# A change to a kernel

A Trainium2 kernel in Tile for eight cores. Each change is traced through the code before it is run; then its result is given, and at the end why.

## The inputs

From the reference program:

~~~python
kernel_name = 'mk_xattn_ffn_d1_seqx_r2_58cb96'
~~~

The reference program's inputs, by name, type and shape, before any split over the cores:

~~~text
x: bfloat16 [2, 2048, 512]
ctx_768: bfloat16 [2, 77, 384]
L0_xattn_Wq: bfloat16 [512, 512]
L0_xattn_bq: bfloat16 [512]
L0_xattn_Wk: bfloat16 [384, 512]
L0_xattn_bk: bfloat16 [512]
L0_xattn_Wv: bfloat16 [384, 512]
L0_xattn_bv: bfloat16 [512]
L0_xattn_Wo: bfloat16 [512, 512]
L0_xattn_bo: bfloat16 [512]
L0_ffn_U1: bfloat16 [512, 128]
L0_ffn_V1: bfloat16 [128, 2048]
L0_ffn_b1: bfloat16 [2048]
L0_ffn_U2: bfloat16 [2048, 128]
L0_ffn_V2: bfloat16 [128, 512]
L0_ffn_b2: bfloat16 [512]
~~~

## The kernel

This version passes the check below.

~~~python
import concourse.tile as tile
import concourse.bass as bass
from concourse import mybir
from concourse.libnrt import PhysicalAddress, logical_to_physical_core_id
from concourse.kernels.custom_comms.operand import get_peer_info
BF = mybir.dt.bfloat16
F32 = mybir.dt.float32
ACT = mybir.ActivationFunctionType
OP = mybir.AluOpType
ENG = mybir.EngineType
NT = 4
H, D, NKV = 16, 32, 77
C, CKV, R, FF = 512, 384, 128, 2048
SCALE = D ** -0.5
def input_shard_spec():
    return {
        "x": ("core_a", ("core_b", "hbm"), None),
        "ctx_768": ("core_a", None, None),
    }
def kernel(tc, ins, outs):
    nc = tc.nc
    out = outs[0][:, :, :].flatten_outer_dims()
    x_d = ins["x"][:, :, :].flatten_outer_dims()
    ctx_d = ins["ctx_768"][:, :, :].flatten_outer_dims()
    W = {k: ins["L0_xattn_" + k] for k in ("Wq", "bq", "Wk", "bk", "Wv", "bv", "Wo", "bo")}
    W.update({k: ins["L0_ffn_" + k] for k in ("U1", "V1", "b1", "U2", "V2", "b2")})
    with (
        tc.sbuf_pool(name="const", bufs=1) as cp,
        tc.sbuf_pool(name="work", bufs=2) as wp,
        tc.psum_pool(name="ps", bufs=2) as ps_s,
        tc.psum_pool(name="pm", bufs=4) as ps_m,
    ):
        recv = [cp.tile([128, 8, C], BF, name=f"recv{t}") for t in range(NT)]
        osb = [cp.tile([128, C], BF, name=f"osb{t}") for t in range(NT)]
        with tc.collective(replica_groups=[list(range(8))],
                           shared_outs=[recv[t][:] for t in range(NT)], sems=NT) as cc:
            body(tc, nc, cp, wp, ps_s, ps_m, x_d, ctx_d, W, osb)
            send(tc, nc, cc, recv, osb, out)
def send(tc, nc, cc, recv, osb, out):
    for arm in tc.SwitchCoreId([ENG.Pool, ENG.SP], n=512):
        rank = arm.logical % 8
        dst = PhysicalAddress.from_phys(
            logical_to_physical_core_id(arm.logical - rank, arm.node_id_4), node_id=arm.node_id_4)
        if rank == 0:
            cc.wait_entry_barrier(synchronizes=[recv[0][:]])
            for t in range(NT):
                nc.sync.dma_start(out=out[t * 128:(t + 1) * 128, :], in_=osb[t][:])
                cc.wait_inc(cc.sems[t], 16 * 3 + 8 * 4, acquire=[recv[t][:]])
                nc.sync.dma_start(
                    out=out.rearrange("(r t p) c -> t p r c", r=8, p=128)[t, :, 1:8, :],
                    in_=recv[t][:, 1:8, :])
        else:
            info = get_peer_info(arm.pa, dst)
            for t in range(NT):
                cc.remote_dma(recv[t][:, rank, :], osb[t][:], remote_sem=cc.sems[t],
                              pid=dst.pnc, routing_id=dst.rid, dma_engine_mask=info.peer_dma_mask)
def body(tc, nc, cp, wp, ps_s, ps_m, x_d, ctx_d, W, osb):
    x = [cp.tile([128, C], BF, name=f"x{t}") for t in range(NT)]
    ctx = cp.tile([NKV, CKV], BF, name="ctx")
    wk = cp.tile([128, 3, C], BF, name="wk")
    wv = cp.tile([128, 3, C], BF, name="wv")
    wq = cp.tile([128, 4, C], BF, name="wq")
    wo = cp.tile([128, 4, C], BF, name="wo")
    u1 = cp.tile([128, 4, R], BF, name="u1")
    v1 = cp.tile([128, FF], BF, name="v1")
    u2 = cp.tile([128, 16, R], BF, name="u2")
    v2 = cp.tile([128, C], BF, name="v2")
    brow = cp.tile([24, 128], BF, name="brow")
    bvb = cp.tile([NKV, C], BF, name="bvb")
    bob = cp.tile([128, C], BF, name="bob")
    b2b = cp.tile([128, C], BF, name="b2b")
    zero = cp.tile([128, 512], BF, name="zero")
    nc.vector.memset(zero[:], 0.0)
    def kxc(w):
        return W[w][:, :].rearrange("(k p) c -> p k c", p=128)
    nc.sync.dma_start(out=x[0][:], in_=x_d[0:128, :])
    nc.scalar.dma_start(out=ctx[:], in_=ctx_d)
    nc.sync.dma_start(out=wq[:], in_=kxc("Wq"))
    nc.scalar.dma_start(out=brow[0:4, :], in_=W["bq"][:].rearrange("(r c) -> r c", c=128))
    nc.scalar.dma_start(out=brow[4:8, :], in_=W["bk"][:].rearrange("(r c) -> r c", c=128))
    nc.scalar.dma_start(out=brow[8:24, :], in_=W["b1"][:].rearrange("(r c) -> r c", c=128))
    nc.sync.dma_start(out=x[1][:], in_=x_d[128:256, :])
    nc.sync.dma_start(out=wk[:], in_=kxc("Wk"))
    nc.sync.dma_start(out=x[2][:], in_=x_d[256:384, :])
    nc.sync.dma_start(out=x[3][:], in_=x_d[384:512, :])
    nc.sync.dma_start(out=wv[:], in_=kxc("Wv"))
    nc.sync.dma_start(out=bvb[:], in_=W["bv"][:].partition_broadcast(NKV))
    nc.sync.dma_start(out=bob[:], in_=W["bo"][:].partition_broadcast(128))
    nc.sync.dma_start(out=wo[:], in_=kxc("Wo"))
    nc.sync.dma_start(out=u1[:], in_=kxc("U1"))
    nc.sync.dma_start(out=v1[:], in_=W["V1"][:, :])
    nc.sync.dma_start(out=u2[:], in_=kxc("U2"))
    nc.sync.dma_start(out=v2[:], in_=W["V2"][:, :])
    nc.sync.dma_start(out=b2b[:], in_=W["b2"][:].partition_broadcast(128))
    ident = cp.tile([128, 128], BF, name="ident")
    nc.gpsimd.memset(ident[:], 0.0)
    nc.gpsimd.affine_select(out=ident[:], in_=ident[:], compare_op=OP.not_equal, fill=1.0, base=0,
                            pattern=[[-1, 128]], channel_multiplier=1)
    mhalf = cp.tile([128, 1], F32, name="mhalf")
    nc.gpsimd.memset(mhalf[:], -0.5)
    onec = cp.tile([128, 128], BF, name="onec")
    nc.gpsimd.memset(onec[:], 1.0 / C)
    vaug = cp.tile([NKV, H, D + 1], BF, name="vaug")
    nc.gpsimd.memset(vaug[:, :, D:D + 1], 1.0)
    warm = cp.tile([128, 1], F32, name="warm")
    nc.scalar.activation(warm[:], zero[:, 0:1], ACT.Exp)
    def mm_tile(shape, dt=F32):
        return ps_m.tile(shape, dt, name="mm", tag="mm")
    def s_tile(shape):
        return ps_s.tile(shape, F32, name="s", tag="s")
    def warmup(n):
        pz = s_tile([128, 2, 512])
        for _ in range(n):
            nc.tensor.matmul(pz[:, 0, :], zero[:, 0:128], zero[:], start=True, stop=True)
    def small(name, n=1):
        return wp.tile([128, n], F32, name=name, tag=name, bufs=8)
    def stats(src):
        st, mv, ve, rs = small("st", 6), small("mv", 2), small("ve"), small("rs")
        nc.vector.bn_stats(st[:], src)
        nc.vector.bn_aggr(mv[:], st[:])
        nc.gpsimd.tensor_scalar_add(ve[:], mv[:, 1:2], 1e-5)
        nc.gpsimd.tensor_tensor(rs[:], ve[:], mhalf[:], OP.pow)
        return mv, rs
    def transpose4(src):
        pt = mm_tile([128, 4, 128], BF)
        for k in range(4):
            nc.tensor.transpose(pt[:, k, :], src[:, k * 128:(k + 1) * 128], ident[:])
        return pt
    S = [dict() for _ in range(NT)]
    def sb(t, name, shape, dt=BF):
        S[t][name] = cp.tile(shape, dt, name=f"{name}{t}")
        return S[t][name]
    def a_stats(t):
        S[t]["ln"] = stats(x[t][:])
    def a_norm(t, eng):
        mv, rs = S[t]["ln"]
        xn = sb(t, "xn", [128, C])
        eng.tensor_scalar(xn[:], x[t][:], mv[:, 0:1], rs[:], OP.subtract, OP.mult)
    def a_tr(t):
        pt = transpose4(S[t]["xn"])
        xT = sb(t, "xT", [128, 4, 128])
        if t == 0:
            nc.vector.tensor_copy(xT[:], pt[:])
        else:
            nc.scalar.copy(xT[:], pt[:])
    def res_add(t):
        xb = sb(t, "xb", [128, C], F32)
        nc.gpsimd.tensor_tensor(xb[:], x[t][:], bob[:], OP.add)
    def c_tr():
        pt = mm_tile([128, 3, 128], BF)
        for k in range(3):
            nc.tensor.transpose(pt[:, k, 0:NKV], ctx[:, k * 128:(k + 1) * 128], ident[0:NKV, 0:NKV])
        nc.vector.tensor_copy(ctxT[:], pt[:, :, 0:NKV])
        pb = mm_tile([128, 24], BF)
        nc.tensor.transpose(pb[:], brow[:], ident[0:24, 0:24])
        nc.vector.tensor_copy(bcol[:], pb[:])
    def k_proj():
        pk = mm_tile([128, 4, NKV])
        for m in range(4):
            for k in range(3):
                nc.tensor.matmul(pk[:, m, :], wk[:, k, m * 128:(m + 1) * 128], ctxT[:, k, :],
                                 start=(k == 0), stop=(k == 2))
        nc.vector.tensor_tensor(kT[:], pk[:], bcol[:, 4:8].unsqueeze(2).to_broadcast([128, 4, NKV]), OP.add)
    def v_proj():
        pv = mm_tile([128, C])
        for k in range(3):
            nc.tensor.matmul(pv[0:NKV, :], ctxT[:, k, :], wv[:, k, :], start=(k == 0), stop=(k == 2))
        nc.vector.tensor_tensor(vaug[:, :, 0:D], pv[0:NKV, :].rearrange("p (h d) -> p h d", d=D),
                                bvb[:].rearrange("p (h d) -> p h d", d=D), OP.add)
    def u1_center():
        pc = mm_tile([128, R])
        for k in range(4):
            nc.tensor.matmul(pc[:], onec[:], u1[:, k, :], start=(k == 0), stop=(k == 3))
        nc.vector.tensor_tensor(u1c[:], u1[:], pc[:].unsqueeze(1).to_broadcast([128, 4, R]), OP.subtract)
    def q_proj(t):
        pq = mm_tile([128, 4, 128])
        xT = S[t]["xT"]
        for m in range(4):
            for k in range(4):
                nc.tensor.matmul(pq[:, m, :], wq[:, k, m * 128:(m + 1) * 128], xT[:, k, :],
                                 start=(k == 0), stop=(k == 3))
        qT = sb(t, "qT", [128, 4, 128])
        nc.vector.tensor_tensor(qT[:], pq[:], bcol[:, 0:4].unsqueeze(2).to_broadcast([128, 4, 128]), OP.add)
    def scores(t):
        qT = S[t]["qT"]
        pT = sb(t, "pT", [NKV, 2, 2, 4, 128])
        ss = [s_tile([128, 2, 4, 128]) for _ in range(2)]
        for m in range(4):
            for j in range(4):
                nc.tensor.matmul(ss[j // 2][0:NKV, j % 2, m, :], kT[32 * j:32 * j + 32, m, :],
                                 qT[32 * j:32 * j + 32, m, :], start=True, stop=True)
        for i in range(2):
            nc.scalar.activation(pT[:, i], ss[i][0:NKV], ACT.Exp, scale=SCALE)
    def attn_v(t):
        pT = S[t]["pT"]
        on = sb(t, "on", [128, 2, 8, D])
        for b in range(2):
            o = mm_tile([128, 8, D + 1])
            for hh in range(8):
                h = b * 8 + hh
                m, j = h // 4, h % 4
                nc.tensor.matmul(o[:, hh, :], pT[:, j // 2, j % 2, m, :], vaug[:, h, :], start=True, stop=True)
            rd = rdall[:, t, b].unsqueeze(2)
            nc.vector.reciprocal(rd, o[:, :, D:D + 1])
            nc.vector.tensor_tensor(on[:, b], o[:, :, 0:D], rd.to_broadcast([128, 8, D]), OP.mult)
    def o_tr(t):
        pt = transpose4(S[t]["on"][:].rearrange("p b h d -> p (b h d)"))
        oT = sb(t, "oT", [128, 4, 128])
        nc.vector.tensor_copy(oT[:], pt[:])
    def o_proj(t):
        oT = S[t]["oT"]
        pw = mm_tile([128, C])
        for k in range(4):
            nc.tensor.matmul(pw[:], oT[:, k, :], wo[:, k, :], start=(k == 0), stop=(k == 3))
        x1 = sb(t, "x1", [128, C])
        nc.vector.tensor_tensor(x1[:], pw[:], S[t]["xb"][:], OP.add)
        S[t]["rs"] = stats(x1[:])[1]
        x1b = sb(t, "x1b", [128, C], F32)
        nc.gpsimd.tensor_tensor(x1b[:], x1[:], b2b[:], OP.add)
    def p_tr(t):
        pt = transpose4(S[t]["x1"])
        x1T = sb(t, "x1T", [128, 4, 128])
        nc.scalar.copy(x1T[:], pt[:])
    def p_proj(t):
        x1T = S[t]["x1T"]
        pp = mm_tile([128, R])
        for k in range(4):
            nc.tensor.matmul(pp[:], x1T[:, k, :], u1c[:, k, :], start=(k == 0), stop=(k == 3))
        p = sb(t, "p", [128, R])
        nc.vector.tensor_scalar(p[:], pp[:], S[t]["rs"][:], None, OP.mult)
    def p_fin(t):
        pt = mm_tile([128, 128], BF)
        nc.tensor.transpose(pt[:], S[t]["p"][:], ident[:])
        nc.vector.tensor_copy(p1[t // 2][:, (t % 2) * 128:(t % 2) * 128 + 128], pt[:])
    TG = 256
    p1 = [cp.tile([R, TG], BF, name=f"p1{g}") for g in range(2)]
    hf = [cp.tile([128, 16, TG], BF, name=f"hf{g}") for g in range(2)]
    q2 = [cp.tile([R, TG], BF, name=f"q2{g}") for g in range(2)]
    pq2 = {}
    def ffn_up(g, c):
        s = s_tile([128, 4, TG])
        for f in range(4):
            nc.tensor.matmul(s[:, f, :], v1[:, (4 * c + f) * 128:(4 * c + f + 1) * 128], p1[g][:],
                             start=True, stop=True)
        for f in range(4):
            ff = 4 * c + f
            nc.scalar.activation(hf[g][:, ff, :], s[:, f, :], ACT.Gelu_apprx_tanh, bias=bcol[:, 8 + ff:9 + ff])
    def ffn_down(g, c):
        if c == 0:
            pq2[g] = mm_tile([128, TG])
        for f in range(4 * c, 4 * c + 4):
            nc.tensor.matmul(pq2[g][:], u2[:, f, :], hf[g][:, f, :], start=(f == 0), stop=(f == 15))
        if c == 3:
            nc.vector.tensor_copy(q2[g][:], pq2[g][:])
    def ffn_out(t):
        py = mm_tile([128, C])
        nc.tensor.matmul(py[:], q2[t // 2][:, (t % 2) * 128:(t % 2) * 128 + 128], v2[:], start=True, stop=True)
        nc.vector.tensor_tensor(osb[t][:], py[:], S[t]["x1b"][:], OP.add)
    ctxT = cp.tile([128, 3, NKV], BF, name="ctxT")
    bcol = cp.tile([128, 24], F32, name="bcol")
    kT = cp.tile([128, 4, NKV], BF, name="kT")
    u1c = cp.tile([128, 4, R], BF, name="u1c")
    rdall = cp.tile([128, NT, 2, 8], F32, name="rdall")
    with tc.manual_schedule(engines={ENG.PE, ENG.Activation, ENG.DVE, ENG.Pool}):
        warmup(10)
        a_stats(0)
        a_norm(0, nc.vector)
        c_tr()
        a_tr(0)
        a_stats(1)
        a_norm(1, nc.vector)
        q_proj(0)
        k_proj()
        a_tr(1)
        a_stats(2)
        a_norm(2, nc.gpsimd)
        scores(0)
        q_proj(1)
        a_stats(3)
        a_norm(3, nc.vector)
        v_proj()
        scores(1)
        a_tr(2)
        res_add(0)
        q_proj(2)
        attn_v(0)
        a_tr(3)
        scores(2)
        o_tr(0)
        q_proj(3)
        attn_v(1)
        res_add(1)
        u1_center()
        o_proj(0)
        scores(3)
        o_tr(1)
        p_tr(0)
        res_add(2)
        o_proj(1)
        attn_v(2)
        p_proj(0)
        p_tr(1)
        res_add(3)
        o_tr(2)
        p_fin(0)
        o_proj(2)
        p_proj(1)
        attn_v(3)
        p_fin(1)
        ffn_up(0, 0)
        o_tr(3)
        p_tr(2)
        ffn_up(0, 1)
        o_proj(3)
        p_proj(2)
        ffn_down(0, 0)
        ffn_up(0, 2)
        p_tr(3)
        p_fin(2)
        ffn_down(0, 1)
        ffn_up(0, 3)
        p_proj(3)
        ffn_down(0, 2)
        p_fin(3)
        ffn_up(1, 0)
        ffn_down(0, 3)
        ffn_up(1, 1)
        ffn_out(0)
        ffn_down(1, 0)
        ffn_out(1)
        ffn_up(1, 2)
        ffn_down(1, 1)
        ffn_up(1, 3)
        ffn_down(1, 2)
        ffn_down(1, 3)
        ffn_out(2)
        ffn_out(3)
~~~

## The check

Each version is built for the chip and then run in the instruction-level simulator with its race detector on. The run must end, and the outputs must be finite and agree with the reference within bounds. A version can fail by a data race, a semaphore race, a deadlock, NaN or inf, wrong values, a read of memory that it has not written, or a refusal by the build. The simulator fills memory that was never written with NaN and refuses most reads of bytes that still belong to an earlier tile. Tile gives a tile its slot at its first write; tiles of one tag take their slots in the order in which the code first writes them, while other ready work may be reordered; a deadlock over slots is found when the kernel is built.

## Change 1, to the kernel above

~~~diff
--- before.py
+++ after.py
@@ -12,6 +12,7 @@
 H, D, NKV = 16, 32, 77
 C, CKV, R, FF = 512, 384, 128, 2048
 SCALE = D ** -0.5
+CLAMP = 1e4
 def input_shard_spec():
     return {
         "x": ("core_a", ("core_b", "hbm"), None),
@@ -100,6 +101,8 @@
     nc.gpsimd.memset(mhalf[:], -0.5)
     onec = cp.tile([128, 128], BF, name="onec")
     nc.gpsimd.memset(onec[:], 1.0 / C)
+    ones = cp.tile([128, 1], BF, name="ones")
+    nc.gpsimd.memset(ones[:], 1.0)
     vaug = cp.tile([NKV, H, D + 1], BF, name="vaug")
     nc.gpsimd.memset(vaug[:, :, D:D + 1], 1.0)
     warm = cp.tile([128, 1], F32, name="warm")
@@ -112,15 +115,6 @@
         pz = s_tile([128, 2, 512])
         for _ in range(n):
             nc.tensor.matmul(pz[:, 0, :], zero[:, 0:128], zero[:], start=True, stop=True)
-    def small(name, n=1):
-        return wp.tile([128, n], F32, name=name, tag=name, bufs=8)
-    def stats(src):
-        st, mv, ve, rs = small("st", 6), small("mv", 2), small("ve"), small("rs")
-        nc.vector.bn_stats(st[:], src)
-        nc.vector.bn_aggr(mv[:], st[:])
-        nc.gpsimd.tensor_scalar_add(ve[:], mv[:, 1:2], 1e-5)
-        nc.gpsimd.tensor_tensor(rs[:], ve[:], mhalf[:], OP.pow)
-        return mv, rs
     def transpose4(src):
         pt = mm_tile([128, 4, 128], BF)
         for k in range(4):
@@ -128,12 +122,19 @@
         return pt
     S = [dict() for _ in range(NT)]
     def sb(t, name, shape, dt=BF):
-        S[t][name] = cp.tile(shape, dt, name=f"{name}{t}")
+        if name not in S[t]:
+            S[t][name] = cp.tile(shape, dt, name=f"{name}{t}")
         return S[t][name]
+    def stats(t, n, src):
+        st, mv, ve, rs = (sb(t, f"{k}{n}", [128, w], F32) for k, w in (("st", 6), ("mv", 2), ("ve", 1), ("rs", 1)))
+        nc.vector.bn_stats(st[:], src)
+        nc.vector.bn_aggr(mv[:], st[:])
+        nc.gpsimd.tensor_scalar_add(ve[:], mv[:, 1:2], 1e-5)
+        nc.gpsimd.tensor_tensor(rs[:], ve[:], mhalf[:], OP.pow)
     def a_stats(t):
-        S[t]["ln"] = stats(x[t][:])
+        stats(t, 1, x[t][:])
     def a_norm(t, eng):
-        mv, rs = S[t]["ln"]
+        mv, rs = S[t]["mv1"], S[t]["rs1"]
         xn = sb(t, "xn", [128, C])
         eng.tensor_scalar(xn[:], x[t][:], mv[:, 0:1], rs[:], OP.subtract, OP.mult)
     def a_tr(t):
@@ -214,7 +215,7 @@
             nc.tensor.matmul(pw[:], oT[:, k, :], wo[:, k, :], start=(k == 0), stop=(k == 3))
         x1 = sb(t, "x1", [128, C])
         nc.vector.tensor_tensor(x1[:], pw[:], S[t]["xb"][:], OP.add)
-        S[t]["rs"] = stats(x1[:])[1]
+        stats(t, 2, x1[:])
         x1b = sb(t, "x1b", [128, C], F32)
         nc.gpsimd.tensor_tensor(x1b[:], x1[:], b2b[:], OP.add)
     def p_tr(t):
@@ -227,11 +228,46 @@
         for k in range(4):
             nc.tensor.matmul(pp[:], x1T[:, k, :], u1c[:, k, :], start=(k == 0), stop=(k == 3))
         p = sb(t, "p", [128, R])
-        nc.vector.tensor_scalar(p[:], pp[:], S[t]["rs"][:], None, OP.mult)
+        nc.vector.tensor_scalar(p[:], pp[:], S[t]["rs2"][:], None, OP.mult)
     def p_fin(t):
         pt = mm_tile([128, 128], BF)
         nc.tensor.transpose(pt[:], S[t]["p"][:], ident[:])
         nc.vector.tensor_copy(p1[t // 2][:, (t % 2) * 128:(t % 2) * 128 + 128], pt[:])
+    def guard():
+        rd = rdall[:].rearrange("p t b h -> p (t b h)")
+        cl = cp.tile([128, NT * H], F32, name="cl")
+        ok = cp.tile([128, NT * H], BF, name="ok")
+        cnt = cp.tile([1, 1], mybir.dt.int32, name="cnt")
+        nc.vector.tensor_scalar(cl[:], rd, 1e-30, 1e30, OP.max, OP.min)
+        nc.vector.tensor_tensor(ok[:], cl[:], rd, OP.is_equal)
+        pc = mm_tile([1, NT * H])
+        nc.tensor.matmul(pc[:], ones[:], ok[:], start=True, stop=True)
+        with nc.allow_low_precision(reason="a count of at most 8192"):
+            nc.vector.tensor_reduce(cnt[:], pc[:], mybir.AxisListType.X, OP.add)
+        return nc.values_load(cnt[:], engines=[ENG.PE, ENG.Activation, ENG.DVE, ENG.Pool],
+                              min_val=0, max_val=128 * NT * H)
+    def slow_scores(t):
+        qT, pT = S[t]["qT"], S[t]["pT"]
+        ss = [s_tile([128, 2, 512]) for _ in range(2)]
+        for m in range(4):
+            for j in range(4):
+                nc.tensor.matmul(ss[j // 2][:, j % 2, m * NKV:(m + 1) * NKV], qT[32 * j:32 * j + 32, m, :],
+                                 kT[32 * j:32 * j + 32, m, :], start=True, stop=True)
+        for i in range(2):
+            sv = ss[i][:, :, 0:4 * NKV].rearrange("p j (m k) -> p j m k", k=NKV)
+            sc = wp.tile([128, 2, 4, NKV], F32, name="sc", tag="sc")
+            mx = wp.tile([128, 2, 4], F32, name="mx", tag="mx")
+            pe = wp.tile([128, 2, 4, NKV], BF, name="pe", tag="pe")
+            nc.vector.tensor_scalar(sc[:], sv, SCALE, CLAMP, OP.mult, OP.min)
+            nc.vector.tensor_scalar_max(sc[:], sc[:], -CLAMP)
+            nc.vector.tensor_reduce(mx[:], sc[:], mybir.AxisListType.X, OP.max)
+            nc.vector.tensor_tensor(sc[:], sc[:], mx[:].unsqueeze(3).to_broadcast([128, 2, 4, NKV]), OP.subtract)
+            nc.scalar.activation(pe[:], sc[:], ACT.Exp)
+            for jj in range(2):
+                pt = mm_tile([128, 4, 128], BF)
+                for m in range(4):
+                    nc.tensor.transpose(pt[0:NKV, m, :], pe[:, jj, m, :], ident[:])
+                nc.vector.tensor_copy(pT[:, i, jj], pt[0:NKV])
     TG = 256
     p1 = [cp.tile([R, TG], BF, name=f"p1{g}") for g in range(2)]
     hf = [cp.tile([128, 16, TG], BF, name=f"hf{g}") for g in range(2)]
@@ -307,6 +343,18 @@
         p_proj(1)
         attn_v(3)
         p_fin(1)
+        okc = guard()
+        with tc.If(okc < 128 * NT * H, preferred_fallthrough_block=False):
+            for t in range(NT):
+                slow_scores(t)
+                attn_v(t)
+                if t < 3:
+                    o_tr(t)
+                    o_proj(t)
+                if t < 2:
+                    p_tr(t)
+                    p_proj(t)
+                    p_fin(t)
         ffn_up(0, 0)
         o_tr(3)
         p_tr(2)
~~~

### Trace

1. The diff, in order.
- `CLAMP = 1e4` is added.
- `ones` [128,1] BF is added in the const pool, with a Pool memset.
- `small` and the old `stats` go, and with them the rotating work tags `st`, `mv`, `ve`, `rs` (bufs=8).
- `sb` now reuses an existing entry. The new `stats(t, n, src)` uses const tiles `st1`…`rs2` per t. `a_stats`, `a_norm`, `o_proj` and `p_proj` follow that naming.
- `guard()` adds `cl`, `ok`, `cnt`, one `mm` PSUM tile and a register load on four engines.
- `slow_scores` adds two `s` tiles, work tags `sc`, `mx`, `pe`, and four `mm` tiles per call.
- The schedule gains `guard()` and a `tc.If` that replays parts of the pipeline after `p_fin(1)`.

2. Do the renamed statistics keep writer and reader together? `stats(t, 1, ...)` writes `mv1` and `rs1`, and `a_norm` reads `S[t]["mv1"], S[t]["rs1"]`. `stats(t, 2, x1[:])` writes `rs2`, and `p_proj` reads `S[t]["rs2"]`. For t=0 the names are `st10`, `mv10`, `ve10`, `rs10`, then `st20` and so on. `p1{g}` gives `p10`, `p11`, while `sb(t,"p")` gives `p0`…`p3`. `x{t}` gives `x0`…`x3`, while `sb(t,"x1")` gives `x10`…`x13`. No two of these tiles share a tag. Each of them has its own storage, so the eight-deep rotation is no longer needed. Widths 6, 2, 1, 1 match the old ones.

3. Can the reuse in `sb` hide a missing write? On the straight path each (t, name) is asked for once and written at once. In the replay, `on`, `oT`, `x1`, `x1b`, `x1T`, `p` and the statistics already exist for the t values used: `o_tr` and `o_proj` for 0..2 and `p_tr`, `p_proj`, `p_fin` for 0..1 all precede the guard. No const tile takes its first write inside the conditional, so skipping the block leaves none unwritten.

4. `guard` input: `rdall` is [128,4,2,8], flattened to 64 columns. Writers are `attn_v(0)` to `attn_v(3)`, each with b=0,1. `attn_v(3)` stands two calls before `guard()`, so all 64 columns on 128 partitions are written. Reciprocal and the clamp are both VectorE work on the tracked tile `rdall`. The skill page on VectorE warns that DRAIN does not protect a same-engine read-after-write; Tile derives the required semaphore from the access history.

5. `guard` arithmetic: `cl` is max with 1e-30, then min with 1e30. A sum near 77 gives rd near 0.013, unchanged by the clamp, so `is_equal` writes 1.0. The matmul has `ones` [128,1] as stationary and `ok` [128,64] as moving: output [1,64], each 128.0. The reduce gives 64·128 = 8192 = `128 * NT * H`. BF holds 1.0 exactly, PSUM sums in fp32, and 8192 is far below 2^24, so int32 `cnt` is exact. Bounds 0 and 8192 contain it. The condition `okc < 8192` is then false.

6. Are the guard's operands legal? The matmul writes fp32 PSUM, 256 bytes of one bank. The reduce has one PSUM input, runs along the free axis and writes SBUF. Its int32 output stands under `allow_low_precision`. `cnt` is SBUF, so Pool can load it too. `ones` is written by Pool before PE reads it, a tracked dependency.

7. Do the engines in the conditional have the value? Its body uses PE (matmul, transpose), Activation (Exp, the copy in `p_tr`), DVE, and Pool (statistics and `x1b`). `values_load` names exactly those four. No DMA and no SP instruction stands inside. The collective's SP and Pool arms come afterwards.

8. PSUM slots: `ps_s` has 2 slots of 4 KiB, which is 4 banks; `ps_m` has 4 slots of one bank; 8 in all. `slow_scores` takes two `s` tiles of 2·512·4 = 4096 bytes. At the conditional, are earlier `s` tiles still held? The last are those of `scores(3)`, whose Exp readers precede `attn_v(3)`. Of `mm` tiles, `pc` ends with the reduce and `pq2[0]` is not yet made. In the body, each `pt` is copied out right after its transposes, and the two `s` tiles are read by i=0 and i=1 before the next t. With t=0,1,2,3 no tile waits on a later first write, so no slot cycle forms.

9. Row tiles in `slow_scores`: j=0..3 start at partitions 0, 32, 64, 96, four row tiles. The skill page on PSUM says different row tiles may not access one bank together. Outputs go to `ss[j // 2][:, j % 2, ...]`, with a 2048-byte step for j%2: four separate banks. For m=3 the columns are 231..307, inside 512. Each matmul is a complete group, so a later `start=True` clearing bits in its bank loses no sum.

10. Slow shapes: qT [32,128] with kT [32,77] gives [128,77]. `sv` is [128,2,4,77], covering columns 0..307, all written. `mx` [128,2,4] is broadcast over 77. `pe[:, jj, m, :]` [128,77] transposes to [77,128] in a BF PSUM tile. The copy fills `pT[:, i, jj]` [77,4,128], the layout `attn_v` indexes by `j // 2`, `j % 2`, `m`. Softmax is shift-invariant, so a taken branch also yields right values.

11. Replay boundary: t=0,1 continue through `p_fin`, t=2 stops after `o_proj`, t=3 after `attn_v`. The lines afterwards begin with `o_tr(3)` and `p_tr(2)`. The boundary matches. `xb` is ready for 0..3 since `res_add(3)` precedes it.

12. Is the conditional allowed inside `manual_schedule`? The printed lines do not show that builder code. `If` is an ordinary Tile construct scheduled as a unit. This stays a residual risk rather than a finding. Added SBUF is under 10 KiB per partition, with large tiles far from the limit.

13. Weighing: no fault follows from the lines. The riskiest new access is the four-engine load of `cnt` steering a block that rewrites live tiles. It closes on the exact count 8192 and on `engines=[ENG.PE, ENG.Activation, ENG.DVE, ENG.Pool]` matching the body. The forecast is a pass, with a build refusal or a deadlock around the conditional as the remaining doubt.

Verdict before the run: it passes the check (chance of passing: 77 in 100).

### Result

The version passed the check.

## Why change 1 passed

A near version read memory that it had not written, or went out of bounds:

~~~text
concourse.bass_interp.WorkerFailure: Worker process crashed during simulation: 1 (exit code 1), 2 (exit code 1), 3 (exit code 1), 4 (exit code 1), 5 (exit code 1), 6 (exit code 1), 7 (exit code 1), 8 (exit code 1)
Worker 1 raised RuntimeError: Attempt to read data for sbuf tensor rs_1010 (id: 146) accessed memory that's potentially conflicting with
- rs_222 (line 119, id: 58)
(The other workers' errors are in this exception's `raised`, and on stderr.)
~~~

From that version to this one:

~~~diff
--- before.py
+++ after.py
@@ -116,13 +116,4 @@
         for _ in range(n):
             nc.tensor.matmul(pz[:, 0, :], zero[:, 0:128], zero[:], start=True, stop=True)
-    def small(name, n=1):
-        return wp.tile([128, n], F32, name=name, tag=name, bufs=8)
-    def stats(src):
-        st, mv, ve, rs = small("st", 6), small("mv", 2), small("ve"), small("rs")
-        nc.vector.bn_stats(st[:], src)
-        nc.vector.bn_aggr(mv[:], st[:])
-        nc.gpsimd.tensor_scalar_add(ve[:], mv[:, 1:2], 1e-5)
-        nc.gpsimd.tensor_tensor(rs[:], ve[:], mhalf[:], OP.pow)
-        return mv, rs
     def transpose4(src):
         pt = mm_tile([128, 4, 128], BF)
@@ -135,8 +126,14 @@
             S[t][name] = cp.tile(shape, dt, name=f"{name}{t}")
         return S[t][name]
+    def stats(t, n, src):
+        st, mv, ve, rs = (sb(t, f"{k}{n}", [128, w], F32) for k, w in (("st", 6), ("mv", 2), ("ve", 1), ("rs", 1)))
+        nc.vector.bn_stats(st[:], src)
+        nc.vector.bn_aggr(mv[:], st[:])
+        nc.gpsimd.tensor_scalar_add(ve[:], mv[:, 1:2], 1e-5)
+        nc.gpsimd.tensor_tensor(rs[:], ve[:], mhalf[:], OP.pow)
     def a_stats(t):
-        S[t]["ln"] = stats(x[t][:])
+        stats(t, 1, x[t][:])
     def a_norm(t, eng):
-        mv, rs = S[t]["ln"]
+        mv, rs = S[t]["mv1"], S[t]["rs1"]
         xn = sb(t, "xn", [128, C])
         eng.tensor_scalar(xn[:], x[t][:], mv[:, 0:1], rs[:], OP.subtract, OP.mult)
@@ -219,5 +216,5 @@
         x1 = sb(t, "x1", [128, C])
         nc.vector.tensor_tensor(x1[:], pw[:], S[t]["xb"][:], OP.add)
-        S[t]["rs"] = stats(x1[:])[1]
+        stats(t, 2, x1[:])
         x1b = sb(t, "x1b", [128, C], F32)
         nc.gpsimd.tensor_tensor(x1b[:], x1[:], b2b[:], OP.add)
@@ -232,5 +229,5 @@
             nc.tensor.matmul(pp[:], x1T[:, k, :], u1c[:, k, :], start=(k == 0), stop=(k == 3))
         p = sb(t, "p", [128, R])
-        nc.vector.tensor_scalar(p[:], pp[:], S[t]["rs"][:], None, OP.mult)
+        nc.vector.tensor_scalar(p[:], pp[:], S[t]["rs2"][:], None, OP.mult)
     def p_fin(t):
         pt = mm_tile([128, 128], BF)
~~~

The place that could break most easily is the row statistic that `p_proj(2)` reads after the `tc.If`. `o_proj(2)` runs before the conditional and again inside it, while `p_proj(2)` stands after it, and the branch is skipped when the count is 8192.

In the near version `small` created a new tile on every call and `S[t]["rs"] = stats(x1[:])[1]` rebound the Python name while the body of the `If` was traced. So `p_proj(2)` read the tile made inside the branch. Under tag `rs` with `bufs=8`, `a_stats` makes four tiles and `o_proj(0..2)` three; the replay makes the 8th, 9th and 10th. The 10th takes the slot of the 2nd, that of `a_stats(1)`. With the branch skipped, its first write never ran. The message names a read of `rs_1010` against `rs_222`; the 10th and 2nd tiles, with `p_proj(2)` as reader, are the likely meaning.

Here the statistics go through `sb`, whose `if name not in S[t]` makes `stats(t, 2, ...)` write the same const tile on the replay. `rs2` of t=2 is therefore written by the unconditional `o_proj(2)` whichever way the branch goes. The rule, that a slot is given at the first write and stale bytes may not be read, comes from the stated check; the conflict comes from the message.

On a chip. No chip run of this version is shown, and a pass in the simulator leaves that open.

The trace in hindsight. The forecast was right. Step 3 decided it: the statistics exist before the conditional, and "No const tile takes its first write inside the conditional".

Step 11 is false in "The lines afterwards begin with `o_tr(3)` and `p_tr(2)`": the first is `ffn_up(0, 0)`, which reads `p1[0]`, and the replay's `p_fin(0)` and `p_fin(1)` rewrite that tile.

Step 13 ranked the `cnt` load as the riskiest access; the near run shows it was the statistic carried across the branch.

Step 12 left the conditional inside `manual_schedule` to unseen builder code; the pass settles that it builds. Step 10's values for a taken branch are not run, if the count was 8192 as step 5 works out.

To carry over. When a conditional replays a stage that allocates from a rotating tag, check which tile the Python name refers to after the block, and whether that tile is written when the branch is skipped.
